# A change to a kernel

A Trainium2 kernel in Tile for eight cores. Each change is traced through the code before it is run; then its result is given, and at the end why.

## The inputs

From the reference program:

~~~python
kernel_name = 'mk_adaln_d1_jaxref_r8_531f03'
~~~

The reference program's inputs, by name, type and shape, before any split over the cores:

~~~text
L0_attn_x: bfloat16 [8, 512, 128]
L0_attn_ln1_g: bfloat16 [128]
L0_attn_ln1_b: bfloat16 [128]
L0_attn_ln2_g: bfloat16 [128]
L0_attn_ln2_b: bfloat16 [128]
L0_attn_att_time_mix: bfloat16 [1, 1, 128]
L0_attn_att_combined_mix: bfloat16 [1, 1, 128]
L0_attn_time_decay: bfloat16 [128]
L0_attn_time_first: bfloat16 [128]
L0_attn_Wk: bfloat16 [128, 128]
L0_attn_Wv: bfloat16 [128, 128]
L0_attn_Wr: bfloat16 [128, 128]
L0_attn_Wo: bfloat16 [128, 128]
L0_attn_ffn_time_mix: bfloat16 [1, 1, 128]
L0_attn_ffn_combined_mix: bfloat16 [1, 1, 128]
L0_attn_Fk: bfloat16 [512, 128]
L0_attn_Fv: bfloat16 [128, 512]
L0_attn_Fr: bfloat16 [128, 128]
L0_ffn_w_router: bfloat16 [16, 128]
L0_ffn_gate_up_proj: bfloat16 [16, 128, 512]
L0_ffn_down_proj: bfloat16 [16, 256, 128]
L0_ffn_w_gate: bfloat16 [256, 128]
L0_ffn_w_up: bfloat16 [256, 128]
L0_ffn_w_down: bfloat16 [128, 256]
L0_c: bfloat16 [8, 128]
L0_wmod: bfloat16 [128, 768]
~~~

## The kernel

This version passes the check below. Parts that the changes do not touch are left out, as marked.

~~~python
import math
import concourse.tile as tile
from concourse import bass, mybir
F32 = mybir.dt.float32
BF16 = mybir.dt.bfloat16
F16 = mybir.dt.float16
I32 = mybir.dt.int32
ALU = mybir.AluOpType
AF = mybir.ActivationFunctionType
AX = mybir.AxisListType
EPS = 1e-5
C = 128
T = 512
E = 16
CAP = 64
NDYN = 7
NST = E * CAP
NSLOT = NST + NDYN * CAP
NG = NST // 128
NGD = (NDYN + 1) // 2
LN2 = math.log(2.0)
SQC = math.sqrt(C)
# ... lines 23 to 26 left out
        self.n0, self.t0, self.c0 = ((0, 258), (258, 512))[k][0], ((0, 258), (258, 512))[k][1], (3, 2)[k]
        self.w0 = (self.t0 - self.n0) // self.c0
        self.pit = self.w0 + self.w0 % 2
        self.m0, self.m1 = ((0, 257), (257, 512))[k]
        self.ch2 = (((0, 86), (86, 86), (172, 85)), ((257, 128), (385, 127)))[k]
        self.f0, self.f1 = ((0, 256), (256, 512))[k]
# ... lines 33 to 37 left out
def _body(tc, ins, outs, dbg):
    nc = tc.nc
    V, S, G, PE = nc.vector, nc.scalar, nc.gpsimd, nc.tensor
    A, B = Piece(0), Piece(1)
    with (
        tc.tile_pool(name="const", bufs=1) as cp,
# ... lines 44 to 46 left out
    ):
        def ps(name, dt=F32):
            w = 512 if dt == F32 else 1024
            return pp.tile([128, w], dt, name=name, tag="ps")
        def ld(t, src):
            nc.sync.dma_start(out=t, in_=src)
        def row(n):
            src = ins[n]
            return src[None, :] if len(src.shape) == 1 else src[:, :] if len(src.shape) == 2 else src[0]
# ... lines 56 to 78 stand in the diff
        fv_raw = wp.tile([128, 512], BF16, name="fv_raw")
        ld(fv_raw[:], ins["L0_attn_Fv"][:, :])
        rt_raw = wp.tile([E, C], BF16, name="rt_raw")
        ld(rt_raw[:], ins["L0_ffn_w_router"][:, :])
# ... lines 83 to 85 left out
        ld(wg_raw[:], ins["L0_ffn_w_gate"].rearrange("(k p) c -> p k c", p=128))
        ld(wu_raw[:], ins["L0_ffn_w_up"].rearrange("(k p) c -> p k c", p=128))
        ld(wd_raw[:], ins["L0_ffn_w_down"][:, :])
        GU = wp.tile([128, E, 512], BF16, name="GU")
# ... lines 90 to 96 left out
        GUv = GU[:].rearrange("h e (t f k) -> h e t f k", t=2, k=2)
# ... lines 98 to 101 left out
        def warm(n, w=512):
            for _ in range(n):
                PE.matmul(pwarm[:, 0:w], lhsT=wtile[:, 0:128], rhs=wtile[:, 0:w], start=True, stop=True)
        idF = cp.tile([128, 128], F32, name="idF")
        idB = cp.tile([128, 128], BF16, name="idB")
        idH = cp.tile([128, 128], F16, name="idH")
        icen = cp.tile([128, 128], F32, name="icen")
        sm = cp.tile([128, 32], F32, name="sm")
        col = lambda i: sm[:, i : i + 1]
        mhalf = cp.tile([128, 4], F32, name="mhalf")
        cst = cp.tile([128, 3], F32, name="cst")
        lo = cp.tile([128, 2], F32, name="lo")
        ek = cp.tile([1, 132], F32, name="ek")
        scr = cp.tile([128, 2], F32, name="scr")
# ... lines 116 to 122 stand in the diff
        V.memset(mhalf[:], -0.5)
        V.memset(cst[:, 0:1], 127.0 * LN2)
        V.memset(cst[:, 1:2], SQB)
# ... lines 126 to 132 left out
        V.tensor_scalar(out=icen[:], in0=idF[:], scalar1=-1.0 / C, scalar2=None, op0=ALU.add)
        V.tensor_copy(idB[:], idF[:])
        hc, ss1, rs0, rs1, st0, mv0, xn = {}, {}, {}, {}, {}, {}, {}
        for p in (A, B):
            hc[p] = wp.tile([128, p.c0, C + 1], F32, name=f"hc{p.k}")
            G.memset(hc[p][:, :, C : C + 1], math.sqrt(C * EPS))
            ss1[p] = wp.tile([p.w0, p.c0], F32, name=f"ss1{p.k}")
            rs0[p] = wp.tile([p.w0, p.c0], F32, name=f"rs0{p.k}")
            rs1[p] = wp.tile([p.w0, p.c0], F32, name=f"rs1{p.k}")
            st0[p] = wp.tile([p.w0, p.c0, 6], F32, name=f"st0{p.k}")
            mv0[p] = wp.tile([p.w0, p.c0, 2], F32, name=f"mv0{p.k}")
            xn[p] = wp.tile([p.w0, p.c0, C], F32, name=f"xn{p.k}")
        xl = wp.tile([128, T + 2], F32, name="xl")
        x2 = wp.tile([128, T + 2], F32, name="x2")
        aa = wp.tile([128, T + 1], F32, name="aa")
        bb = wp.tile([128, T + 1], F32, name="bb")
        for t in (xl, x2):
            G.memset(t[:, 0:1], 0.0)
# ... lines 151 to 156 stand in the diff
        V.scalar_tensor_tensor(out=col(1), in0=col(0), scalar=1.0, in1=cc[:], op0=ALU.add, op1=ALU.mult)
        V.tensor_scalar(out=schl[:, 0:1], in0=col(1), scalar1=0.5, scalar2=None, op0=ALU.mult)
        V.scalar_tensor_tensor(out=schl[:, 1:2], in0=col(1), scalar=0.5, in1=schl[:, 0:1], op0=ALU.mult, op1=ALU.subtract)
        def modcol(dst, blk):
            for h in range(2):
                PE.matmul(dst, lhsT=wmod[:, blk * C : blk * C + C], rhs=schl[:, h : h + 1], start=(h == 0), stop=(h == 1))
        def modrow(dst, lo_, hi_):
            for h in range(2):
                PE.matmul(dst, lhsT=scB[:, h, :], rhs=wmod[:, lo_:hi_], start=(h == 0), stop=(h == 1))
# ... lines 166 to 169 left out
        sqd = wp.tile([128, C + 1], F32, name="sqd")
        def xT_in(p):
            pxt = ps("pxt", BF16)
            for j in range(p.c0):
                PE.transpose(out=pxt[:, j * p.pit : j * p.pit + p.w0], in_=xin[p][:, j, :], identity=idB[0 : p.w0, 0 : p.w0])
            S.copy(out=xT[:, p.n0 : p.t0].rearrange("c (p j) -> c p j", j=p.c0),
                   in_=pxt[:, 0 : p.pit * p.c0].rearrange("c (j p) -> c p j", j=p.c0)[:, 0 : p.w0, :])
        def x_stats(p):
# ... lines 178 to 181 left out
            G.tensor_scalar(out=rs0[p][:], in0=mv0[p][:, :, 1], scalar1=EPS, scalar2=None, op0=ALU.add)
            G.tensor_tensor(out=rs0[p][:], in0=rs0[p][:], in1=mhalf[0 : p.w0, 0 : p.c0], op=ALU.pow)
        def s_ln01(p):
            xv = xT[:, p.n0 : p.t0].rearrange("c (p j) -> c p j", j=p.c0)
            for j in range(p.c0):
                pt0 = ps("pt0")
                PE.matmul(pt0[0 : p.w0, 0:C], lhsT=xv[:, :, j], rhs=M[:], start=True, stop=True)
# ... lines 189 to 195 stand in the diff
            for j in range(p.c0):
                V.tensor_scalar(out=xn[p][:, j, :], in0=hc[p][0 : p.w0, j, 0:C], scalar1=rs1[p][:, j : j + 1], scalar2=None,
                                op0=ALU.mult)
                PE.transpose(out=pxl[p][:, j * p.w0 : (j + 1) * p.w0], in_=xn[p][:, j, :], identity=idF[0 : p.w0, 0 : p.w0])
        vc = cp.tile([128, 10], F32, name="vc")
        g1, b1, tm1, cm1, td, tf, g2, b2, tm2, cm2 = [vc[:, i : i + 1] for i in range(10)]
        def mixcoef(al, be, tm, cm, tmp):
            V.tensor_scalar(out=tmp, in0=tm, scalar1=-1.0, scalar2=1.0, op0=ALU.mult, op1=ALU.add)
            V.scalar_tensor_tensor(out=al, in0=cm, scalar=lo[:, 0:1], in1=tmp, op0=ALU.mult, op1=ALU.add)
            V.tensor_tensor(out=be, in0=cm, in1=lo[:, 1:2], op=ALU.mult)
        ed, eu = col(5), col(6)
        al1, be1, al2, be2 = col(8), col(9), col(10), col(11)
        g1s, g1t, b1t, g2s, g2t, b2t = col(20), col(14), col(15), col(24), col(16), col(17)
        am0 = wp.tile([128, T], F32, name="am0")
        axm = wp.tile([128, T], F32, name="axm")
        fm0 = wp.tile([128, T], F32, name="fm0")
        fxm = wp.tile([128, T], F32, name="fxm")
        def s_mixa(p):
            def o(ap):
                return ap.rearrange("c (p j) -> c p j", j=p.c0)
            src = pxl[p][:, 0 : p.t0 - p.n0].rearrange("c (j p) -> c p j", j=p.c0)
            S.activation(out=o(xl[:, 1 + p.n0 : 1 + p.t0]), in_=src, func=AF.Identity, scale=g1s, bias=b1)
            S.activation(out=o(am0[:, p.n0 : p.t0]), in_=src, func=AF.Identity, scale=g1t, bias=b1t)
        def s_mixb(xs_, m0, xm, al, be, a, b):
            V.scalar_tensor_tensor(out=m0[:, a:b], in0=xs_[:, a:b], scalar=al, in1=m0[:, a:b], op0=ALU.mult, op1=ALU.add)
            V.scalar_tensor_tensor(out=xm[:, a:b], in0=xs_[:, a + 2 : b + 2], scalar=be, in1=m0[:, a:b], op0=ALU.mult, op1=ALU.add)
        wT = cp.tile([128, 3, C], F32, name="wT")
        woT = cp.tile([128, C], F32, name="woT")
# ... lines 224 to 231 left out
        def kvr(p):
            a, b = p.m0, p.m1
            pkvr[p] = [ps("pk"), ps("pvv"), ps("pr")]
            for i, d in enumerate(pkvr[p]):
                PE.matmul(d[:, 0 : b - a], lhsT=wT[:, i, :], rhs=axm[:, a:b], start=True, stop=True)
        def k_exp(p):
            a, b = p.m0, p.m1
            S.activation(out=kk[:, a:b], in_=pkvr[p][0][:, 0 : b - a], func=AF.Relu, scale=-1.0, bias=cst[:, 2:3])
            S.activation(out=kk[:, a:b], in_=kk[:, a:b], func=AF.Exp, scale=-1.0, bias=cst[:, 2:3])
        def r_tanh(p):
            a, b = p.m0, p.m1
            S.activation(out=th[:, a:b], in_=pkvr[p][2][:, 0 : b - a], func=AF.Tanh, scale=0.5)
            G.tensor_scalar(out=th[:, a:b], in0=th[:, a:b], scalar1=1.0, scalar2=None, op0=ALU.add)
# ... lines 245 to 248 left out
        def t_kv(p):
            a, b = p.m0, p.m1
            V.tensor_tensor(out=kv[:, a:b], in0=kk[:, a:b], in1=pkvr[p][1][:, 0 : b - a], op=ALU.mult)
        def t_den(p):
            a, b = p.m0, p.m1
            scan(bb, kk, p)
            V.scalar_tensor_tensor(out=den[:, a:b], in0=kk[:, a:b], scalar=eu, in1=bb[:, a:b], op0=ALU.mult, op1=ALU.add)
            S.activation(out=r0[:, a:b], in_=den[:, a:b].bitcast(I32), func=AF.Exp, scale=-LN2 / 2.0**23, bias=cst[:, 0:1])
            G.tensor_tensor(out=th[:, a:b], in0=th[:, a:b], in1=r0[:, a:b], op=ALU.mult)
        def t_num(p):
            a, b = p.m0, p.m1
            scan(aa, kv, p)
            V.scalar_tensor_tensor(out=num[:, a:b], in0=kv[:, a:b], scalar=eu, in1=aa[:, a:b], op0=ALU.mult, op1=ALU.add)
        def t_t(p):
            a, b = p.m0, p.m1
            V.tensor_tensor(out=den[:, a:b], in0=den[:, a:b], in1=r0[:, a:b], op=ALU.mult)
            S.activation(out=den[:, a:b], in_=den[:, a:b], func=AF.Square, scale=SQA, bias=cst[:, 1:2])
        def t_sr(p):
            a, b = p.m0, p.m1
            V.tensor_tensor(out=num[:, a:b], in0=num[:, a:b], in1=th[:, a:b], op=ALU.mult)
        def t_z(p):
            a, b = p.m0, p.m1
            V.scalar_tensor_tensor(out=zz[:, a:b], in0=den[:, a:b], scalar=POLYC, in1=num[:, a:b], op0=ALU.add, op1=ALU.mult)
        ss2, rs2, px1, xn2, px2 = {}, {}, {}, {}, {}
        for p in (A, B):
            nch = len(p.ch2)
            ss2[p] = wp.tile([128, nch], F32, name=f"ss2{p.k}")
            rs2[p] = wp.tile([128, nch], F32, name=f"rs2{p.k}")
# ... lines 277 to 292 stand in the diff
                if j % 2:
                    S.activation(out=xn2[p][0:n, j, :], in_=px1[p][j][0:n, 0:C], func=AF.Copy, scale=rs2[p][0:n, j : j + 1])
                else:
                    V.tensor_scalar(out=xn2[p][0:n, j, :], in0=px1[p][j][0:n, 0:C], scalar1=rs2[p][0:n, j : j + 1], scalar2=None,
                                    op0=ALU.mult)
                PE.transpose(out=px2[p][:, s - p.m0 : s - p.m0 + n], in_=xn2[p][0:n, j, :], identity=idF[0:n, 0:n])
        def s_x2(p):
            w = p.m1 - p.m0
            S.activation(out=x2[:, 1 + p.m0 : 1 + p.m1], in_=px2[p][:, 0:w], func=AF.Identity, scale=g2s, bias=b2)
            S.activation(out=fm0[:, p.m0 : p.m1], in_=px2[p][:, 0:w], func=AF.Identity, scale=g2t, bias=b2t)
        def s_xm2(p):
            s_mixb(x2, fm0, fxm, al2, be2, p.f0, p.f1)
        fkvT = cp.tile([128, 8, C], F32, name="fkvT")
        frT = cp.tile([128, C], F32, name="frT")
        ga, gah, cb1 = col(21), col(22), col(23)
        kf = wp.tile([128, 4, T], F32, name="kf")
        th2 = wp.tile([128, T], F32, name="th2")
        xg = wp.tile([128, T], F32, name="xg")
        qq = wp.tile([128, T], F32, name="qq")
        xo = wp.tile([128, T], F32, name="xo")
        def fk(p, k):
# ... lines 314 to 316 left out
            S.activation(out=kf[:, k, a:b], in_=pfk[:, 0 : b - a], func=AF.Relu)
            (V if k % 2 else G).tensor_tensor(out=kf[:, k, a:b], in0=kf[:, k, a:b], in1=kf[:, k, a:b], op=ALU.mult)
        def fr(p):
            a, b = p.f0, p.f1
            prr = ps("prr")
            PE.matmul(prr[:, 0 : b - a], lhsT=frT[:], rhs=fxm[:, a:b], start=True, stop=True)
            S.activation(out=th2[:, a:b], in_=prr[:, 0 : b - a], func=AF.Tanh, scale=0.5)
# ... lines 324 to 335 stand in the diff
        CB = cp.tile([128, C], F32, name="CB")
        SB = cp.tile([128, C], BF16, name="SB")
        GB = cp.tile([128, C], F32, name="GB")
        mr = cp.tile([128, 384], F32, name="mr")
        mc = cp.tile([128, 3], F32, name="mc")
        ss3 = wp.tile([128, 4], F32, name="ss3")
        rs3 = wp.tile([128, 4], F32, name="rs3")
        hb = wp.tile([128, 4, C], BF16, name="hb")
        hb0 = wp.tile([128, 4, C], BF16, name="hb0")
# ... lines 345 to 374 stand in the diff
            pcu[p] = ps("pcum")
            o = pcu[p][:, 0 : 2 * E]
            b0 = 3 + 2 * p.k
            PE.matmul(o, lhsT=ltri[:], rhs=ohp[:, b0 * E : (b0 + 2) * E], start=True, stop=False)
            nd = 1 + 2 * p.k
            for d in range(1, nd + 1):
                PE.matmul(o, lhsT=onesB[:], rhs=ohp[:, (b0 - d) * E : (b0 - d + 2) * E], start=False, stop=(d == nd))
            S.activation(out=score[:, js], in_=mx[:, js], func=AF.Tanh, scale=0.5)
        def s_hb(p):
# ... lines 384 to 390 stand in the diff
        def s_pc(p):
            pc[p] = wp.tile([128, 2, E], F32, name=f"pc{p.k}")
            V.tensor_tensor(out=pc[p][:], in0=pcu[p][:, 0 : 2 * E].rearrange("p (j e) -> p j e", j=2), in1=e64[:], op=ALU.add)
        def s_hT(p):
            js = slice(2 * p.k, 2 * p.k + 2)
            pht = ps("pht", BF16)
# ... lines 397 to 400 left out
            xov = xo[:, p.f0 : p.f1].rearrange("c (p i) -> c p i", i=2)
# ... lines 402 to 404 left out
        def clamp_gate(eng, out, g, w, name):
# ... lines 406 to 408 left out
            eng.tensor_scalar(out=m[:], in0=m[:], scalar1=-1.0, scalar2=None, op0=ALU.add)
            eng.tensor_tensor(out=a[:], in0=g, in1=m[:], op=ALU.mult)
            eng.tensor_scalar(out=a[:], in0=a[:], scalar1=0.25, scalar2=None, op0=ALU.max)
# ... lines 412 to 588 stand in the diff
        V.tensor_tensor(out=gt[:, :, 0:NDYN], in0=pcnt[:, 0:E].unsqueeze(2).broadcast_to([128, E, NDYN]),
                        in1=thr[:].unsqueeze(1).broadcast_to([128, E, NDYN]), op=ALU.is_gt)
        V.tensor_reduce(out=ovf[:, 1 : 1 + E], in_=gt[:], axis=AX.X, op=ALU.add)
        s_pc(B)
        dd = wp.tile([128, E], F32, name="dd")
        V.tensor_tensor_scan(out=dd[:], data0=ones16[:], data1=ovf[:, 0:E], initial=float(E - 1), op0=ALU.mult, op1=ALU.add)
        af = wp.tile([128, 4, E], F32, name="af")
        for p in (A, B):
            js = slice(2 * p.k, 2 * p.k + 2)
            V.scalar_tensor_tensor(out=af[:, js, :], in0=pcu[p][:, 0 : 2 * E].rearrange("p (j e) -> p j e", j=2), scalar=float(CAP),
                                   in1=dd[:].unsqueeze(1).broadcast_to([128, 2, E]), op0=ALU.is_ge, op1=ALU.mult)
        for p in (A, B):
            js = slice(2 * p.k, 2 * p.k + 2)
            V.scalar_tensor_tensor(out=af[:, js, :], in0=af[:, js, :], scalar=float(CAP), in1=pc[p][:], op0=ALU.mult, op1=ALU.add)
        V.tensor_tensor(out=af[:], in0=af[:], in1=oh, op=ALU.mult)
# ... lines 604 to 634 stand in the diff
            PE.matmul(pus[:], lhsT=gudT[:, 2 + k, :], rhs=hT[:], start=True, stop=True)
# ... lines 636 to 684 stand in the diff
            for b in range(8):
                o = py[(b % 2) * 64 : (b % 2) * 64 + 64, (b // 2) * C : (b // 2) * C + C]
                for k in range(2):
# ... lines 688 to 709 stand in the diff
            for q, b in enumerate(bs):
                for k in range(2):
                    PE.matmul(py[0:CAP, q * C : q * C + C], lhsT=hm[:, k, NST + b * CAP : NST + b * CAP + CAP],
# ... lines 713 to 733 stand in the diff
            return
        with tc.collective(replica_groups=[list(range(8))], shared_outs=[every[0][:], every[1][:]], sems=2) as ccx:
            for h in range(2):
                ccx.remote_dma_broadcast_einops(every[h][:], ot[h][:], remote_sem=ccx.sems[h], repeat="R p f -> S p R f")
            for h in range(2):
                ccx.wait_inc(ccx.sems[h], 16, acquire=[every[h][:]])
        for h in range(2):
            nc.sync.dma_start(out=outs[0][:, h * 256 : h * 256 + 256, :].rearrange("r (p j) c -> p r (j c)", j=2), in_=every[h][:])
~~~

## The check

Each version is built for the chip and then run in the instruction-level simulator with its race detector on. The run must end, and the outputs must be finite and agree with the reference within bounds. A version can fail by a data race, a semaphore race, a deadlock, NaN or inf, wrong values, a read of memory that it has not written, or a refusal by the build. The simulator fills memory that was never written with NaN and refuses most reads of bytes that still belong to an earlier tile. Tile gives a tile its slot at its first write; tiles of one tag take their slots in the order in which the code first writes them, while other ready work may be reordered; a deadlock over slots is found when the kernel is built.

## Change 1, to the kernel above

~~~diff
--- before.py
+++ after.py
@@ -56,23 +56,25 @@
         cc = wp.tile([128, 1], BF16, name="cc")
         ld(cc[:], ins["L0_c"].rearrange("o c -> c o"))
         wmod = wp.tile([128, 6 * C], BF16, name="wmod")
-        ld(wmod[:], ins["L0_wmod"][:, :])
+        ld(wmod[:, 0 : 2 * C], ins["L0_wmod"][:, 0 : 2 * C])
         xin = {}
         for p in (A, B):
             xin[p] = wp.tile([p.w0, p.c0, C], BF16, name=f"xin{p.k}")
             ld(xin[p][:], ins["L0_attn_x"][0, p.n0 : p.t0].rearrange("(p j) c -> p j c", j=p.c0))
-        vecA = wp.tile([6, C], BF16, name="vecA")
-        for i, n in enumerate(["ln1_g", "ln1_b", "att_time_mix", "att_combined_mix", "time_decay", "time_first"]):
-            ld(vecA[i : i + 1, :], row("L0_attn_" + n))
+        vecA = wp.tile([4, C], BF16, name="vecA")
+        vecB = wp.tile([6, C], BF16, name="vecB")
         wraw = {}
         def ldw(n):
             wraw[n] = wp.tile([128, C], BF16, name="raw_" + n)
             ld(wraw[n][:], ins["L0_attn_" + n][:, :])
-        for n in ["Wk", "Wv", "Wr", "Wo"]:
+        for i, n in enumerate(["ln1_g", "ln1_b", "att_time_mix", "att_combined_mix"]):
+            ld(vecA[i : i + 1, :], row("L0_attn_" + n))
+        for n in ["Wk", "Wv", "Wr"]:
             ldw(n)
-        vecB = wp.tile([4, C], BF16, name="vecB")
-        for i, n in enumerate(["ln2_g", "ln2_b", "ffn_time_mix", "ffn_combined_mix"]):
+        for i, n in enumerate(["time_decay", "time_first", "ln2_g", "ln2_b", "ffn_time_mix", "ffn_combined_mix"]):
             ld(vecB[i : i + 1, :], row("L0_attn_" + n))
+        ldw("Wo")
+        ld(wmod[:, 2 * C :], ins["L0_wmod"][:, 2 * C :])
         fk_raw = wp.tile([128, 4, C], BF16, name="fk_raw")
         ld(fk_raw[:], ins["L0_attn_Fk"].rearrange("(k p) c -> p k c", p=128))
         ldw("Fr")
@@ -116,7 +118,7 @@
         V.memset(scr[:], 0.0)
         V.memset(idF[:], 1.0)
         V.memset(wtile[:], 0.0)
-        warm(8)
+        warm(5)
         S.activation(out=scr[:, 1:2], in_=scr[:, 0:1], func=AF.Tanh)
         G.affine_select(out=idF[:], in_=idF[:], pattern=[[-1, 128]], base=0, channel_multiplier=1,
                         compare_op=ALU.is_equal, fill=0.0)
@@ -151,6 +153,23 @@
             G.memset(t[:, T + 1 : T + 2], 0.0)
         G.memset(aa[:, 0:1], 0.0)
         G.memset(bb[:, 0:1], 0.0)
+        onesH = cp.tile([128, 128], F16, name="onesH")
+        thr = cp.tile([128, NDYN], F32, name="thr")
+        ones16 = cp.tile([128, E], F32, name="ones16")
+        gt = wp.tile([128, E, NDYN + 1], F32, name="gt")
+        ovf = wp.tile([128, 1 + E], F32, name="ovf")
+        iota_s = cp.tile([128, NSLOT], F16, name="iota_s")
+        slot_id = cp.tile([128, NG + NGD], F32, name="slot_id")
+        c14e = cp.tile([1, E], F32, name="c14e")
+        bidx = cp.tile([1, NDYN], F32, name="bidx")
+        ohp = wp.tile([128, 7 * E], BF16, name="ohp")
+        ltri = cp.tile([128, 128], BF16, name="ltri")
+        onesB = cp.tile([128, 128], BF16, name="onesB")
+        e64 = cp.tile([128, 2, E], F32, name="e64")
+        G.iota(iota_s[:], pattern=[[1, NSLOT]], base=0, channel_multiplier=0, allow_small_or_imprecise_dtypes=True)
+        G.memset(ohp[:, 0 : 3 * E], 0.0)
+        G.memset(onesB[:], 1.0)
+        G.iota(e64[:], pattern=[[0, 2], [CAP, E]], base=0, channel_multiplier=0, allow_small_or_imprecise_dtypes=True)
         schl = cp.tile([128, 2], BF16, name="schl")
         scB = cp.tile([128, 2, 128], BF16, name="scB")
         S.activation(out=col(0), in_=cc[:], func=AF.Tanh, scale=0.5)
@@ -189,7 +208,12 @@
                 V.scalar_tensor_tensor(out=hc[p][0 : p.w0, j, 0:C], in0=pt0[0 : p.w0, 0:C], scalar=rs0[p][:, j : j + 1],
                                        in1=SA[0 : p.w0, :], op0=ALU.mult, op1=ALU.add)
                 S.activation(out=sqd[0 : p.w0, :], in_=hc[p][0 : p.w0, j, :], func=AF.Square, accum_out=ss1[p][:, j : j + 1])
-                G.tensor_tensor(out=rs1[p][:, j : j + 1], in0=ss1[p][:, j : j + 1], in1=mhalf[0 : p.w0, 0:1], op=ALU.pow)
+                if j != 1 or p.c0 == 2:
+                    a = 0 if j == 0 else 1
+                    if p.c0 == 2 and j == 0:
+                        continue
+                    a = 0 if p.c0 == 2 else a
+                    G.tensor_tensor(out=rs1[p][:, a : j + 1], in0=ss1[p][:, a : j + 1], in1=mhalf[0 : p.w0, a : j + 1], op=ALU.pow)
         pxl = {}
         def s_xn(p):
             pxl[p] = ps("pxl")
@@ -277,16 +301,22 @@
             xn2[p] = wp.tile([128, nch, C], F32, name=f"xn2{p.k}")
         def eps_col(t, n, at):
             PE.matmul(t[0:n, at : at + 1], lhsT=ek[:, 0:n], rhs=ek[:, 128:129], start=True, stop=True)
-        def s_wo(p):
+        def s_wo_a(p):
             px1[p] = []
             for j, (s, n) in enumerate(p.ch2):
                 t = ps("px1")
                 px1[p].append(t)
                 eps_col(t, n, C)
                 PE.matmul(t[0:n, 0:C], lhsT=xl[:, 1 + s : 1 + s + n], rhs=icen[:], start=True, stop=False)
+        def s_wo_b(p):
+            for j, (s, n) in enumerate(p.ch2):
+                t = px1[p][j]
                 PE.matmul(t[0:n, 0:C], lhsT=zz[:, s : s + n], rhs=woT[:], start=False, stop=True)
                 S.activation(out=sqd[0:n, :], in_=t[0:n, 0 : C + 1], func=AF.Square, accum_out=ss2[p][0:n, j : j + 1])
-                G.tensor_tensor(out=rs2[p][0:n, j : j + 1], in0=ss2[p][0:n, j : j + 1], in1=mhalf[0:n, 0:1], op=ALU.pow)
+                if j == 0 and len(p.ch2) == 3:
+                    G.tensor_tensor(out=rs2[p][:, 0:1], in0=ss2[p][:, 0:1], in1=mhalf[:, 0:1], op=ALU.pow)
+            a = len(p.ch2) - 2
+            G.tensor_tensor(out=rs2[p][:, a:], in0=ss2[p][:, a:], in1=mhalf[:, 0:2], op=ALU.pow)
         def s_n2(p):
             px2[p] = ps("px2")
             for j, (s, n) in enumerate(p.ch2):
@@ -324,12 +354,15 @@
         def s_xg(p):
             a, b = p.f0, p.f1
             V.scalar_tensor_tensor(out=xg[:, a:b], in0=x2[:, 1 + a : 1 + b], scalar=ga, in1=xT[:, a:b], op0=ALU.mult, op1=ALU.add)
-        def s_fv(p):
+        pkv = {}
+        def fv(p, k):
             a, b = p.f0, p.f1
-            pkv = ps("pkv")
-            for k in range(4):
-                PE.matmul(pkv[:, 0 : b - a], lhsT=fkvT[:, 4 + k, :], rhs=kf[:, k, a:b], start=(k == 0), stop=(k == 3))
-            V.scalar_tensor_tensor(out=qq[:, a:b], in0=th2[:, a:b], scalar=1.0, in1=pkv[:, 0 : b - a], op0=ALU.add, op1=ALU.mult)
+            if k == 0:
+                pkv[p] = ps("pkv")
+            PE.matmul(pkv[p][:, 0 : b - a], lhsT=fkvT[:, 4 + k, :], rhs=kf[:, k, a:b], start=(k == 0), stop=(k == 3))
+        def s_xo(p):
+            a, b = p.f0, p.f1
+            V.scalar_tensor_tensor(out=qq[:, a:b], in0=th2[:, a:b], scalar=1.0, in1=pkv[p][:, 0 : b - a], op0=ALU.add, op1=ALU.mult)
             V.scalar_tensor_tensor(out=xo[:, a:b], in0=qq[:, a:b], scalar=gah, in1=xg[:, a:b], op0=ALU.mult, op1=ALU.add)
         rall = cp.tile([128, C + E], F32, name="rall")
         KE = cp.tile([128, E], F32, name="KE")
@@ -345,30 +378,28 @@
         lg = wp.tile([128, 4, E], F32, name="lg")
         mx = wp.tile([128, 4], F32, name="mx")
         score = wp.tile([128, 4], F32, name="score")
-        ohp = wp.tile([128, 7 * E], BF16, name="ohp")
         oh = ohp[:, 3 * E :].rearrange("p (j e) -> p j e", j=4)
-        ltri = cp.tile([128, 128], BF16, name="ltri")
-        onesB = cp.tile([128, 128], BF16, name="onesB")
-        e64 = cp.tile([128, 2, E], F32, name="e64")
         xoT = wp.tile([128, 4, C], F32, name="xoT")
         hT = wp.tile([128, T], BF16, name="hT")
         pc, pcu, regs = {}, {}, {}
-        def s_reg(p):
+        def s_reg_a(p):
+            for i in range(2):
+                regs[2 * p.k + i] = ps("reg3")
+                eps_col(regs[2 * p.k + i], 128, E + C)
+        def s_reg_b(p):
             xov = xo[:, p.f0 : p.f1].rearrange("c (p i) -> c p i", i=2)
             for i in range(2):
                 j = 2 * p.k + i
-                r = ps("reg3")
-                regs[j] = r
-                eps_col(r, 128, C)
-                PE.matmul(r[:, 0:C], lhsT=xov[:, :, i], rhs=rall[:, 0:C], start=True, stop=True)
-                PE.matmul(r[:, C + 1 : C + 1 + E], lhsT=xov[:, :, i], rhs=rall[:, C : C + E], start=True, stop=True)
-                S.activation(out=sqd[:, :], in_=r[:, 0 : C + 1], func=AF.Square, accum_out=ss3[:, j : j + 1])
-                G.tensor_tensor(out=rs3[:, j : j + 1], in0=ss3[:, j : j + 1], in1=mhalf[:, 0:1], op=ALU.pow)
+                r = regs[j]
+                PE.matmul(r[:, 0 : C + E], lhsT=xov[:, :, i], rhs=rall[:], start=True, stop=True)
+                S.activation(out=sqd[:, :], in_=r[:, E : E + C + 1], func=AF.Square, accum_out=ss3[:, j : j + 1])
+            js = slice(2 * p.k, 2 * p.k + 2)
+            G.tensor_tensor(out=rs3[:, js], in0=ss3[:, js], in1=mhalf[:, 0:2], op=ALU.pow)
         def s_route(p):
             js = slice(2 * p.k, 2 * p.k + 2)
             for i in range(2):
                 j = 2 * p.k + i
-                V.scalar_tensor_tensor(out=lg[:, j, :], in0=regs[j][:, C + 1 : C + 1 + E], scalar=rs3[:, j : j + 1], in1=KE[:],
+                V.scalar_tensor_tensor(out=lg[:, j, :], in0=regs[j][:, 0:E], scalar=rs3[:, j : j + 1], in1=KE[:],
                                        op0=ALU.mult, op1=ALU.add)
             V.tensor_reduce(out=mx[:, js], in_=lg[:, js, :], axis=AX.X, op=ALU.max)
             V.tensor_tensor(out=oh[:, js, :], in0=lg[:, js, :], in1=mx[:, js].unsqueeze(2).broadcast_to([128, 2, E]), op=ALU.is_equal)
@@ -384,7 +415,7 @@
             js = slice(2 * p.k, 2 * p.k + 2)
             for i in range(2):
                 j = 2 * p.k + i
-                V.scalar_tensor_tensor(out=hb0[:, j, :], in0=regs[j][:, 0:C], scalar=rs3[:, j : j + 1], in1=CB[:],
+                V.scalar_tensor_tensor(out=hb0[:, j, :], in0=regs[j][:, E : E + C], scalar=rs3[:, j : j + 1], in1=CB[:],
                                        op0=ALU.mult, op1=ALU.mult)
                 G.tensor_tensor(out=hb[:, j, :], in0=hb0[:, j, :], in1=SB[:], op=ALU.add)
             G.tensor_scalar(out=score[:, js], in0=score[:, js], scalar1=0.5, scalar2=0.5, op0=ALU.mult, op1=ALU.add)
@@ -412,177 +443,183 @@
             eng.tensor_tensor(out=out, in0=a[:], in1=m[:], op=ALU.mult)
         pca = ps("pca")
         modcol(pca[:, 0:1], 1)
-        V.tensor_copy(scB[:], schl[:].unsqueeze(2).broadcast_to([128, 2, 128]))
         V.tensor_scalar(out=col(2), in0=pca[:, 0:1], scalar1=1.0, scalar2=None, op0=ALU.add)
         V.tensor_scalar(out=gI[:], in0=icen[:], scalar1=col(2), scalar2=None, op0=ALU.mult)
         xT_in(A)
+        V.tensor_copy(scB[:], schl[:].unsqueeze(2).broadcast_to([128, 2, 128]))
         pM = ps("pM")
         PE.matmul(pM[:, 0:128], lhsT=icen[:], rhs=gI[:], start=True, stop=True)
         S.copy(out=M[:], in_=pM[:, 0:128])
+        x_stats(A)
         psa = ps("psa")
         modrow(psa[:, 0:128], 0, 128)
         S.activation(out=SA[:], in_=psa[:, 0:128], func=AF.Copy, scale=1.0, accum_out=col(3))
-        x_stats(A)
+        xT_in(B)
+        x_stats(B)
         V.tensor_scalar(out=col(4), in0=col(3), scalar1=1.0 / C, scalar2=None, op0=ALU.mult)
         V.tensor_scalar(out=SA[:], in0=SA[:], scalar1=col(4), scalar2=None, op0=ALU.subtract)
-        warm(1)
+        for p in (A, B):
+            G.memset(ss2[p][:], 1.0)
+        warm(2)
         s_ln01(A)
-        xT_in(B)
-        x_stats(B)
-        warm(2)
         pva = ps("pva", BF16)
-        PE.transpose(out=pva[:, 0:6], in_=vecA[:], identity=idB[0:6, 0:6])
-        s_xn(A)
-        V.tensor_copy(vc[:, 0:6], pva[:, 0:6])
+        PE.transpose(out=pva[:, 0:4], in_=vecA[:], identity=idB[0:4, 0:4])
+        s_ln01(B)
+        V.tensor_copy(vc[:, 0:4], pva[:, 0:4])
         V.tensor_scalar(out=g1s, in0=g1, scalar1=SQC, scalar2=None, op0=ALU.mult)
         V.tensor_tensor(out=b1t, in0=b1, in1=tm1, op=ALU.mult)
         V.tensor_tensor(out=g1t, in0=g1s, in1=tm1, op=ALU.mult)
-        s_ln01(B)
         mixcoef(al1, be1, tm1, cm1, col(12))
+        pw = ps("pw", BF16)
+        for i, n in enumerate(["Wk", "Wv", "Wr"]):
+            PE.transpose(out=pw[:, i * C : i * C + C], in_=wraw[n][:], identity=idB[:])
+        S.copy(out=wT[:], in_=pw[:, 0 : 3 * C].rearrange("p (a c) -> p a c", a=3))
+        warm(2)
+        s_xn(A)
         s_mixa(A)
-        pw = ps("pw", BF16)
-        for i, n in enumerate(["Wk", "Wv", "Wr", "Wo"]):
-            PE.transpose(out=pw[:, i * C : i * C + C], in_=wraw[n][:], identity=idB[:])
+        warm(3)
         s_xn(B)
-        S.copy(out=wT[:], in_=pw[:, 0 : 3 * C].rearrange("p (a c) -> p a c", a=3))
         s_mixb(xl, am0, axm, al1, be1, A.m0, A.m1)
+        s_mixa(B)
+        G.memset(ltri[:], 1.0)
+        G.affine_select(out=ltri[:], in_=ltri[:], pattern=[[1, 128]], base=0, channel_multiplier=-1,
+                        compare_op=ALU.is_gt, fill=0.0)
+        G.tensor_copy(idH[:], idB[:])
+        G.memset(onesH[:], 1.0)
+        G.iota(thr[:], pattern=[[CAP, NDYN]], base=CAP, channel_multiplier=0, allow_small_or_imprecise_dtypes=True)
+        G.memset(ones16[:], 1.0)
+        G.memset(gt[:, :, NDYN : NDYN + 1], -1.0)
+        G.memset(ovf[:, 0:1], 0.0)
+        G.iota(slot_id[:], pattern=[[128, NG + NGD]], base=0, channel_multiplier=1, allow_small_or_imprecise_dtypes=True)
+        G.iota(c14e[:], pattern=[[1, E]], base=-(E - 2), channel_multiplier=0, allow_small_or_imprecise_dtypes=True)
+        G.iota(bidx[:], pattern=[[1, NDYN]], base=0, channel_multiplier=0, allow_small_or_imprecise_dtypes=True)
+        pvb = ps("pvb", BF16)
+        PE.transpose(out=pvb[:, 0:6], in_=vecB[:], identity=idB[0:6, 0:6])
+        PE.transpose(out=pvb[:, 16 : 16 + C], in_=wraw["Wo"][:], identity=idB[:])
+        kvr(A)
+        V.tensor_copy(vc[:, 4:10], pvb[:, 0:6])
         S.activation(out=col(7), in_=td, func=AF.Exp)
+        s_mixb(xl, am0, axm, al1, be1, B.m0, B.m1)
+        k_exp(A)
         S.activation(out=ed, in_=col(7), func=AF.Exp, scale=-1.0)
         S.activation(out=eu, in_=tf, func=AF.Exp)
-        warm(3)
-        kvr(A)
-        s_mixa(B)
-        k_exp(A)
-        s_mixb(xl, am0, axm, al1, be1, B.m0, B.m1)
+        kvr(B)
         r_tanh(A)
-        kvr(B)
         t_kv(A)
-        t_den(A)
         k_exp(B)
-        S.activation(out=woT[:], in_=pw[:, 3 * C : 4 * C], func=AF.Copy, scale=0.5, accum_out=col(18))
-        t_num(A)
-        r_tanh(B)
-        t_t(A)
-        t_kv(B)
-        t_sr(A)
-        V.tensor_scalar(out=col(19), in0=col(18), scalar1=1.0 / C, scalar2=None, op0=ALU.mult)
-        V.tensor_scalar(out=woT[:], in0=woT[:], scalar1=col(19), scalar2=None, op0=ALU.subtract)
-        t_z(A)
+        pmc = ps("pmc")
+        for i, blk in enumerate((2, 3, 4)):
+            modcol(pmc[:, i : i + 1], blk)
         pf = ps("pf", BF16)
         for k in range(4):
             PE.transpose(out=pf[:, k * C : k * C + C], in_=fk_raw[:, k, :], identity=idB[:])
+        t_den(A)
+        r_tanh(B)
+        S.activation(out=woT[:], in_=pvb[:, 16 : 16 + C], func=AF.Copy, scale=0.5, accum_out=col(18))
         for k in range(4):
             PE.transpose(out=pf[:, 512 + k * C : 512 + k * C + C], in_=fv_raw[:, k * C : k * C + C], identity=idB[:])
-        pvb = ps("pvb", BF16)
-        PE.transpose(out=pvb[:, 0:4], in_=vecB[:], identity=idB[0:4, 0:4])
-        PE.transpose(out=pvb[:, 16 : 16 + C], in_=wraw["Fr"][:], identity=idB[:])
-        pmc = ps("pmc")
-        for i, blk in enumerate((2, 3, 4)):
-            modcol(pmc[:, i : i + 1], blk)
+        t_num(A)
+        t_t(A)
+        V.tensor_scalar(out=col(19), in0=col(18), scalar1=1.0 / C, scalar2=None, op0=ALU.mult)
+        t_kv(B)
+        t_sr(A)
+        V.tensor_scalar(out=woT[:], in0=woT[:], scalar1=col(19), scalar2=None, op0=ALU.subtract)
+        V.tensor_copy(mc[:], pmc[:, 0:3])
+        s_wo_a(A)
+        t_z(A)
+        clamp_gate(G, ga, mc[:, 0:1], 1, "ga")
         warm(3)
-        s_wo(A)
+        s_wo_b(A)
         t_den(B)
-        S.copy(out=fkvT[:, 0:4, :], in_=pf[:, 0:512].rearrange("p (a c) -> p a c", a=4))
-        t_num(B)
-        s_n2(A)
-        t_t(B)
-        V.tensor_copy(vc[:, 6:10], pvb[:, 0:4])
         V.tensor_scalar(out=g2s, in0=g2, scalar1=SQC, scalar2=None, op0=ALU.mult)
         V.tensor_tensor(out=b2t, in0=b2, in1=tm2, op=ALU.mult)
         V.tensor_tensor(out=g2t, in0=g2s, in1=tm2, op=ALU.mult)
+        S.copy(out=fkvT[:, 0:4, :], in_=pf[:, 0:512].rearrange("p (a c) -> p a c", a=4))
+        t_num(B)
+        mixcoef(al2, be2, tm2, cm2, col(13))
+        warm(2)
+        s_n2(A)
+        t_t(B)
+        s_x2(A)
         t_sr(B)
+        pfr = ps("pfr", BF16)
+        PE.transpose(out=pfr[:, 0:C], in_=wraw["Fr"][:], identity=idB[:])
+        s_wo_a(B)
         t_z(B)
-        s_x2(A)
-        V.tensor_copy(mc[:], pmc[:, 0:3])
-        mixcoef(al2, be2, tm2, cm2, col(13))
-        V.tensor_copy(frT[:], pvb[:, 16 : 16 + C])
-        warm(3)
-        s_wo(B)
-        clamp_gate(G, ga, mc[:, 0:1], 1, "ga")
+        warm(2)
+        s_wo_b(B)
+        s_xm2(A)
+        V.tensor_copy(frT[:], pfr[:, 0:C])
+        S.copy(out=fkvT[:, 4:8, :], in_=pf[:, 512:1024].rearrange("p (a c) -> p a c", a=4))
         G.tensor_scalar(out=gah, in0=ga, scalar1=0.5, scalar2=None, op0=ALU.mult)
         G.tensor_scalar(out=cb1, in0=mc[:, 2:3], scalar1=1.0, scalar2=None, op0=ALU.add)
-        s_xm2(A)
         fk(A, 0)
         fk(A, 1)
         s_n2(B)
-        S.copy(out=fkvT[:, 4:8, :], in_=pf[:, 512:1024].rearrange("p (a c) -> p a c", a=4))
         fk(A, 2)
         fk(A, 3)
+        fr(A)
         s_x2(B)
-        fr(A)
+        s_xg(A)
+        fv(A, 0)
+        fv(A, 1)
         s_xm2(B)
-        s_xg(A)
-        pmr = ps("pmr")
-        modrow(pmr[:, 0:384], 384, 768)
-        S.copy(out=mr[:], in_=pmr[:, 0:384])
-        fk(B, 0)
-        fk(B, 1)
-        s_fv(A)
-        fk(B, 2)
-        fk(B, 3)
-        fr(B)
-        s_xg(B)
+        wrB = cp.tile([128, E], BF16, name="wrB")
+        wrs = cp.tile([128, E], F32, name="wrs")
+        sbc = cp.tile([128, 2, 128], BF16, name="sbc")
+        sbhl = cp.tile([128, 2], BF16, name="sbhl")
+        gudT = cp.tile([128, 6, C], BF16, name="gudT")
         pg = ps("pg", BF16)
         PE.transpose(out=pg[:, 768 : 768 + E], in_=rt_raw[:], identity=idB[0:E, 0:E])
         for k in range(2):
             PE.transpose(out=pg[:, k * C : k * C + C], in_=wg_raw[:, k, :], identity=idB[:])
             PE.transpose(out=pg[:, 256 + k * C : 256 + k * C + C], in_=wu_raw[:, k, :], identity=idB[:])
             PE.transpose(out=pg[:, 512 + k * C : 512 + k * C + C], in_=wd_raw[:, k * C : k * C + C], identity=idB[:])
-        wrB = cp.tile([128, E], BF16, name="wrB")
+        fk(B, 0)
+        fk(B, 1)
         V.tensor_copy(wrB[:], pg[:, 768 : 768 + E])
-        wrs = cp.tile([128, E], F32, name="wrs")
         V.tensor_scalar(out=wrs[:], in0=wrB[:], scalar1=cb1, scalar2=SQC, op0=ALU.mult, op1=ALU.mult)
-        G.tensor_copy(SB[:], mr[:, 0:128])
-        G.tensor_scalar(out=CB[:], in0=mr[:, 128:256], scalar1=1.0, scalar2=SQC, op0=ALU.add, op1=ALU.mult)
-        sbc = cp.tile([128, 2, 128], BF16, name="sbc")
-        sbhl = cp.tile([128, 2], BF16, name="sbhl")
+        S.copy(out=gudT[:], in_=pg[:, 0:768].rearrange("p (a c) -> p a c", a=6))
+        pmr = ps("pmr")
+        modrow(pmr[:, 0:384], 384, 768)
+        S.copy(out=mr[:], in_=pmr[:, 0:384])
+        fv(A, 2)
+        fv(A, 3)
+        fk(B, 2)
+        s_xo(A)
+        G.tensor_copy(rall[:, E : E + C], icen[:])
         G.tensor_copy(sbhl[:, 0:1], mc[:, 1:2])
         G.tensor_tensor(out=sbhl[:, 1:2], in0=mc[:, 1:2], in1=sbhl[:, 0:1], op=ALU.subtract)
         G.tensor_copy(sbc[:], sbhl[:].unsqueeze(2).broadcast_to([128, 2, 128]))
-        G.tensor_copy(rall[:, 0:C], icen[:])
+        fk(B, 3)
+        fr(B)
         prc = ps("prc")
         PE.matmul(prc[:, 0:E], lhsT=icen[:], rhs=wrs[:], start=True, stop=True)
-        V.tensor_copy(rall[:, C : C + E], prc[:, 0:E])
+        V.tensor_copy(rall[:, 0:E], prc[:, 0:E])
+        s_xg(B)
         pke = ps("pke")
         PE.matmul(pke[:, 0:E], lhsT=sbc[:, 0, :], rhs=wrB[:], start=True, stop=False)
         PE.matmul(pke[:, 0:E], lhsT=sbc[:, 1, :], rhs=wrB[:], start=False, stop=True)
         V.tensor_copy(KE[:], pke[:, 0:E])
-        gudT = cp.tile([128, 6, C], BF16, name="gudT")
-        S.copy(out=gudT[:], in_=pg[:, 0:768].rearrange("p (a c) -> p a c", a=6))
-        G.memset(ohp[:, 0 : 3 * E], 0.0)
-        G.memset(ltri[:], 1.0)
-        G.affine_select(out=ltri[:], in_=ltri[:], pattern=[[1, 128]], base=0, channel_multiplier=-1,
-                        compare_op=ALU.is_gt, fill=0.0)
-        G.memset(onesB[:], 1.0)
-        G.iota(e64[:], pattern=[[0, 2], [CAP, E]], base=0, channel_multiplier=0, allow_small_or_imprecise_dtypes=True)
-        s_reg(A)
-        s_fv(B)
+        G.tensor_copy(SB[:], mr[:, 0:128])
+        G.tensor_scalar(out=CB[:], in0=mr[:, 128:256], scalar1=1.0, scalar2=SQC, op0=ALU.add, op1=ALU.mult)
+        s_reg_a(A)
+        fv(B, 0)
+        fv(B, 1)
+        s_reg_b(A)
+        s_reg_a(B)
+        fv(B, 2)
+        fv(B, 3)
+        s_xo(B)
         s_route(A)
         s_hb(A)
         s_pc(A)
-        G.tensor_copy(idH[:], idB[:])
-        onesH = cp.tile([128, 128], F16, name="onesH")
-        G.memset(onesH[:], 1.0)
-        thr = cp.tile([128, NDYN], F32, name="thr")
-        G.iota(thr[:], pattern=[[CAP, NDYN]], base=CAP, channel_multiplier=0, allow_small_or_imprecise_dtypes=True)
-        ones16 = cp.tile([128, E], F32, name="ones16")
-        G.memset(ones16[:], 1.0)
-        gt = wp.tile([128, E, NDYN + 1], F32, name="gt")
-        G.memset(gt[:, :, NDYN : NDYN + 1], -1.0)
-        ovf = wp.tile([128, 1 + E], F32, name="ovf")
-        G.memset(ovf[:, 0:1], 0.0)
-        s_reg(B)
+        warm(2)
+        s_reg_b(B)
         S.activation(out=scr[:, 1:2], in_=scr[:, 0:1], func=AF.Silu)
         s_hT(A)
+        warm(2)
         s_route(B)
-        iota_s = cp.tile([128, NSLOT], F16, name="iota_s")
-        slot_id = cp.tile([128, NG + NGD], F32, name="slot_id")
-        c14e = cp.tile([1, E], F32, name="c14e")
-        bidx = cp.tile([1, NDYN], F32, name="bidx")
-        G.iota(iota_s[:], pattern=[[1, NSLOT]], base=0, channel_multiplier=0, allow_small_or_imprecise_dtypes=True)
-        G.iota(slot_id[:], pattern=[[128, NG + NGD]], base=0, channel_multiplier=1, allow_small_or_imprecise_dtypes=True)
-        G.iota(c14e[:], pattern=[[1, E]], base=-(E - 2), channel_multiplier=0, allow_small_or_imprecise_dtypes=True)
-        G.iota(bidx[:], pattern=[[1, NDYN]], base=0, channel_multiplier=0, allow_small_or_imprecise_dtypes=True)
         pcnt = ps("pcnt")
         for j in range(4):
             PE.matmul(pcnt[:, 0:E], lhsT=onesB[:], rhs=oh[:, j, :], start=(j == 0), stop=(j == 3))
@@ -604,31 +641,29 @@
         dest = wp.tile([128, 4], F32, name="dest")
         V.tensor_reduce(out=dest[:], in_=af[:], axis=AX.X, op=ALU.add)
         inc = wp.tile([1, E], F32, name="inc")
-        G.tensor_tensor(out=inc[:], in0=dd[0:1, :], in1=ovf[0:1, 1 : 1 + E], op=ALU.add)
-        G.tensor_tensor(out=inc[:], in0=inc[:], in1=c14e[:], op=ALU.add)
         ebc = wp.tile([1, NDYN, E], F32, name="ebc")
         ebf = wp.tile([1, NDYN], F32, name="ebf")
         ebi = wp.tile([1, 8], I32, name="ebi")
         P = wp.tile([128, 4, NSLOT], BF16, name="P")
         RNG = ((0, 512), (512, 1024), (1024, NSLOT))
+        xs = wp.tile([128, NSLOT], BF16, name="xs")
+        dg = wp.tile([128, 4, 128], F16, name="dg")
+        db = wp.tile([128, T], F16, name="db")
+        hms = wp.tile([128, 2, T], BF16, name="hms")
+        PT = wp.tile([128, NG + NGD, T], BF16, name="PT")
+        hm = wp.tile([128, 2, NSLOT], BF16, name="hm")
+        ys = wp.tile([128, NG + NGD, C], BF16, name="ys")
         def s_P(r):
             a, b = RNG[r]
             for j in range(4):
                 V.tensor_scalar(out=P[:, j, a:b], in0=iota_s[:, a:b], scalar1=dest[:, j : j + 1], scalar2=score[:, j : j + 1],
                                 op0=ALU.is_equal, op1=ALU.mult)
-        xs = wp.tile([128, NSLOT], BF16, name="xs")
         def s_disp(r):
             a, b = RNG[r]
             pxs = ps("pxs")
             for j in range(4):
                 PE.matmul(pxs[:, 0 : b - a], lhsT=hb[:, j, :], rhs=P[:, j, a:b], start=(j == 0), stop=(j == 3))
             S.copy(out=xs[:, a:b], in_=pxs[:, 0 : b - a])
-        s_P(0)
-        s_hb(B)
-        s_hT(B)
-        dg = wp.tile([128, 4, 128], F16, name="dg")
-        db = wp.tile([128, T], F16, name="db")
-        hms = wp.tile([128, 2, T], BF16, name="hms")
         def s_shared(k):
             pgs, pus = ps("pgs"), ps("pus")
             PE.matmul(pgs[:], lhsT=gudT[:, k, :], rhs=hT[:], start=True, stop=True)
@@ -636,49 +671,27 @@
             sg = wp.tile([128, T], BF16, name="sgs", bufs=2)
             S.activation(out=sg[:], in_=pgs[:], func=AF.Silu)
             return sg, pus
-        sh0 = s_shared(0)
-        s_disp(0)
-        for j in range(4):
-            V.tensor_scalar(out=dg[:, j, :], in0=idH[:], scalar1=dest[:, j : j + 1], scalar2=None, op0=ALU.mult)
-        pdb = ps("pdb")
-        for j in range(4):
-            PE.matmul(pdb[:, j * 128 : j * 128 + 128], lhsT=onesH[:], rhs=dg[:, j, :], start=True, stop=True)
-        S.copy(out=db[:], in_=pdb[:])
-        V.tensor_tensor(out=hms[:, 0, :], in0=sh0[0][:], in1=sh0[1][:], op=ALU.mult)
-        s_P(1)
-        PT = wp.tile([128, NG + NGD, T], BF16, name="PT")
-        pool_g = (0, 2, 4, 6, 8)
+        def s_hms(k, sh):
+            V.tensor_tensor(out=hms[:, k, :], in0=sh[0][:], in1=sh[1][:], op=ALU.mult)
         def s_PT(eng, g):
             eng.tensor_scalar(out=PT[:, g, :], in0=db[:], scalar1=slot_id[:, g : g + 1], scalar2=None, op0=ALU.is_equal)
-        for g in pool_g:
-            s_PT(G, g)
-        clamp_gate(G, GB[:], mr[:, 256:384], 128, "gb")
-        V.tensor_tensor(out=ebc[:], in0=inc[:].unsqueeze(1).broadcast_to([1, NDYN, E]),
-                        in1=bidx[:].unsqueeze(2).broadcast_to([1, NDYN, E]), op=ALU.is_le)
-        V.tensor_reduce(out=ebf[:], in_=ebc[:], axis=AX.X, op=ALU.add)
-        V.tensor_scalar(out=ebi[:, 0:NDYN], in0=ebf[:], scalar1=float(E - 1), scalar2=None, op0=ALU.min)
-        s_P(2)
-        s_disp(1)
-        hm = wp.tile([128, 2, NSLOT], BF16, name="hm")
-        ys = wp.tile([128, NG + NGD, C], BF16, name="ys")
         ev = None
-        def s_gu(r):
+        def s_gu(r, k):
             nb = 8 if r < 2 else NDYN
             w = nb * CAP
             base = r * 512
-            for k in range(2):
-                pgg, puu = ps("pgg"), ps("puu")
-                for t, pt in ((0, pgg), (1, puu)):
-                    for b in range(nb):
-                        if r < 2:
-                            lhs = GUv[:, r * 8 + b, t, :, k]
-                        else:
-                            lhs = GUv[:, bass.ds(ev[b], 1), t, :, k].rearrange("h o f -> h (o f)")
-                        PE.matmul(pt[:, b * CAP : b * CAP + CAP], lhsT=lhs, rhs=xs[:, base + b * CAP : base + b * CAP + CAP],
-                                  start=True, stop=True)
-                sge = wp.tile([128, 512], BF16, name="sge", bufs=2)
-                S.activation(out=sge[:, 0:w], in_=pgg[:, 0:w], func=AF.Silu)
-                V.tensor_tensor(out=hm[:, k, base : base + w], in0=sge[:, 0:w], in1=puu[:, 0:w], op=ALU.mult)
+            pgg, puu = ps("pgg"), ps("puu")
+            for t, pt in ((0, pgg), (1, puu)):
+                for b in range(nb):
+                    if r < 2:
+                        lhs = GUv[:, r * 8 + b, t, :, k]
+                    else:
+                        lhs = GUv[:, bass.ds(ev[b], 1), t, :, k].rearrange("h o f -> h (o f)")
+                    PE.matmul(pt[:, b * CAP : b * CAP + CAP], lhsT=lhs, rhs=xs[:, base + b * CAP : base + b * CAP + CAP],
+                              start=True, stop=True)
+            sge = wp.tile([128, 512], BF16, name="sge", bufs=2)
+            S.activation(out=sge[:, 0:w], in_=pgg[:, 0:w], func=AF.Silu)
+            V.tensor_tensor(out=hm[:, k, base : base + w], in0=sge[:, 0:w], in1=puu[:, 0:w], op=ALU.mult)
         def s_dn(r):
             py = ps("py")
             base = r * 512
@@ -688,22 +701,69 @@
                     PE.matmul(o, lhsT=hm[:, k, base + b * CAP : base + b * CAP + CAP], rhs=DN[:, r * 8 + b, k, :],
                               start=(k == 0), stop=(k == 1))
             S.copy(out=ys[:, r * 4 : r * 4 + 4, :], in_=py[:].rearrange("p (a c) -> p a c", a=4))
-        s_gu(0)
+        pout = []
+        def s_comb(j, gs, first, last):
+            if first:
+                pout.append(ps("pout"))
+                for k in range(2):
+                    PE.matmul(pout[j][:, 0:C], lhsT=hms[:, k, j * 128 : j * 128 + 128], rhs=gudT[:, 4 + k, :], start=(k == 0), stop=False)
+            for i, g in enumerate(gs):
+                n = 64 if (g == NG + NGD - 1 and NDYN % 2) else 128
+                PE.matmul(pout[j][:, 0:C], lhsT=PT[0:n, g, j * 128 : j * 128 + 128], rhs=ys[0:n, g, :], start=False,
+                          stop=(last and i == len(gs) - 1))
+        pool_g = (0, 2, 4, 6, 8)
+        dve_g = (1, 3, 5, 7, 9, 10, 11)
+        warm(3)
+        s_P(0)
+        G.tensor_tensor(out=inc[:], in0=dd[0:1, :], in1=ovf[0:1, 1 : 1 + E], op=ALU.add)
+        G.tensor_tensor(out=inc[:], in0=inc[:], in1=c14e[:], op=ALU.add)
+        s_hT(B)
+        sh0 = s_shared(0)
+        s_disp(0)
+        for j in range(4):
+            V.tensor_scalar(out=dg[:, j, :], in0=idH[:], scalar1=dest[:, j : j + 1], scalar2=None, op0=ALU.mult)
+        s_P(1)
+        V.tensor_tensor(out=ebc[:], in0=inc[:].unsqueeze(1).broadcast_to([1, NDYN, E]),
+                        in1=bidx[:].unsqueeze(2).broadcast_to([1, NDYN, E]), op=ALU.is_le)
+        V.tensor_reduce(out=ebf[:], in_=ebc[:], axis=AX.X, op=ALU.add)
+        V.tensor_scalar(out=ebi[:, 0:NDYN], in0=ebf[:], scalar1=float(E - 1), scalar2=None, op0=ALU.min)
+        pdb = ps("pdb")
+        for j in range(4):
+            PE.matmul(pdb[:, j * 128 : j * 128 + 128], lhsT=onesH[:], rhs=dg[:, j, :], start=True, stop=True)
+        S.copy(out=db[:], in_=pdb[:])
+        s_disp(1)
+        s_hms(0, sh0)
+        s_P(2)
+        for g in pool_g:
+            s_PT(G, g)
+        clamp_gate(G, GB[:], mr[:, 256:384], 128, "gb")
+        s_gu(0, 0)
+        s_gu(0, 1)
+        s_PT(V, 1)
         s_disp(2)
+        s_gu(1, 0)
+        s_gu(1, 1)
+        s_PT(V, 3)
+        s_dn(0)
         sh1 = s_shared(1)
-        V.tensor_tensor(out=hms[:, 1, :], in0=sh1[0][:], in1=sh1[1][:], op=ALU.mult)
-        s_gu(1)
-        s_dn(0)
+        s_hms(1, sh1)
         ev = nc.values_load_multi_w_load_instructions(
             ebi[0:1, 0:NDYN], engines=[mybir.EngineType.PE], min_val=0, max_val=E - 1,
             skip_runtime_bounds_check_because="block experts are clamped to the expert range")
         if isinstance(ev, tuple):
             ev = ev[-1]
-        s_gu(2)
+        s_gu(2, 0)
         s_dn(1)
-        for g in range(NG + NGD):
-            if g not in pool_g:
-                s_PT(V, g)
+        s_PT(V, 5)
+        s_PT(V, 7)
+        s_gu(2, 1)
+        for g in (9, 10, 11):
+            s_PT(V, g)
+        ot = [wp.tile([128, 2 * C], BF16, name=f"ot{h}") for h in range(2)]
+        otf = wp.tile([128, 4, C], F32, name="otf")
+        every = [wp.tile([128, 8, 2 * C], BF16, name=f"every{h}") for h in range(2)]
+        for j in range(4):
+            s_comb(j, range(4), True, False)
         for par in range(2):
             bs = list(range(par, NDYN, 2))
             py = ps("pyd")
@@ -713,21 +773,14 @@
                               rhs=DN[:, bass.ds(ev[b], 1), k, :].rearrange("p o c -> p (o c)"), start=(k == 0), stop=(k == 1))
             (S.copy if par else V.tensor_copy)(out=ys[par * 64 : par * 64 + 64, NG : NG + len(bs), :],
                    in_=py[0:CAP, 0 : len(bs) * C].rearrange("p (a c) -> p a c", c=C))
-        ot = [wp.tile([128, 2 * C], BF16, name=f"ot{h}") for h in range(2)]
-        otf = wp.tile([128, 2 * C], F32, name="otf")
-        every = [wp.tile([128, 8, 2 * C], BF16, name=f"every{h}") for h in range(2)]
+        for j in range(4):
+            s_comb(j, range(4, NG), False, False)
         for h in range(2):
             for i in range(2):
                 j = 2 * h + i
-                pout = ps("pout")
-                o = pout[:, 0:C]
-                for k in range(2):
-                    PE.matmul(o, lhsT=hms[:, k, j * 128 : j * 128 + 128], rhs=gudT[:, 4 + k, :], start=(k == 0), stop=False)
-                for g in range(NG + NGD):
-                    n = 64 if (g == NG + NGD - 1 and NDYN % 2) else 128
-                    PE.matmul(o, lhsT=PT[0:n, g, j * 128 : j * 128 + 128], rhs=ys[0:n, g, :], start=False, stop=(g == NG + NGD - 1))
-                V.tensor_tensor(out=otf[:, i * C : i * C + C], in0=o, in1=GB[:], op=ALU.mult)
-                V.tensor_tensor(out=ot[h][:, i * C : i * C + C], in0=otf[:, i * C : i * C + C], in1=xoT[:, j, :], op=ALU.add)
+                s_comb(j, range(NG, NG + NGD), False, True)
+                V.tensor_tensor(out=otf[:, j, :], in0=pout[j][:, 0:C], in1=GB[:], op=ALU.mult)
+                V.tensor_tensor(out=ot[h][:, i * C : i * C + C], in0=otf[:, j, :], in1=xoT[:, j, :], op=ALU.add)
         ms.__exit__(None, None, None)
         if dbg is not None:
             dbg(locals())
~~~

### Trace

1. Hunks in order.
   - Loads: `wmod` arrives in two halves. `vecA` becomes [4, C], `vecB` becomes [6, C], and `Wo` is loaded after `vecB`.
   - `warm(8)` becomes `warm(5)`.
   - Constants (`onesH`, `thr`, `gt`, `ovf`, `iota_s`, `ohp`, `ltri`, `e64` and others) are declared early, and some are filled early.
   - `s_ln01`: the `rs1` powers are grouped.
   - `s_wo` splits into `s_wo_a` and `s_wo_b`, with the `rs2` powers grouped.
   - `s_fv` splits into `fv` and `s_xo`, with tile `pkv[p]`.
   - `s_reg` splits. The column layout of `regs` becomes router 0:16, hidden 16:144, eps column 144.
   - `s_route` and `s_hb` take the new columns.
   - The main sequence is reordered.
   - The tail: helpers `s_hms`, `s_gu(r, k)` and `s_comb` appear, four `pout` tiles are held, and `otf` becomes [128, 4, C].

2. Loads. `modcol(pca[:, 0:1], 1)` reads `wmod` columns 128:256, and `modrow(psa[:, 0:128], 0, 128)` reads 0:128. Both lie in the first half, 0:256. Blocks 2, 3, 4 and columns 384:768 lie in the second half, written by `ld(wmod[:, 2 * C :], ...)`. The `vc` order is g1, b1, tm1, cm1, td, tf, g2, b2, tm2, cm2. `vecA` fills 0:4 and `vecB` fills 4:10, with time_decay first. The names match.

3. Are any `rs1` columns skipped? For A (c0 = 3): j=0 gives a=0 and writes 0:1, j=1 fails the `if`, and j=2 gives a=1 and writes 1:3. For B (c0 = 2): j=0 continues, and j=1 sets a=0 and writes 0:2. All columns are covered, and `mhalf` has 4 columns.

4. `rs2` reads whole 128-row columns although the accumulator writes only 86 or 85 rows for A. `G.memset(ss2[p][:], 1.0)` for both pieces precedes `s_wo_b`, so the other rows hold 1.0. For A, column 0 is taken at j=0 and columns 1:3 at the end. For B, a=0 and columns 0:2 are taken. Complete.

5. Accumulation bits in `px1`: the eps matmul starts at column 128, then the `xl` matmul starts on 0:128, then `zz` adds with start=False. Each tile is its own bank, and only columns 0:128 accumulate. By the Trainium skill's PSUM page, a starting matmul clears bits and not data, so column 128 keeps eps. In `regs`, eps goes to column 144 and the later start writes 0:144, leaving column 144 as data. The square reads 16:145, which is 129 columns, matching `sqd`.

6. PSUM slots. The `bufs` of the tag and the home of `pwarm` are in left-out lines.
   - After `kvr(B)`, `pvb` and at most six k/v/r tiles are live. Their readers `k_exp`, `r_tanh`, `t_kv` and the `woT` activation need no later tile to free them.
   - At the combine, four `pout` tiles are held and two `pyd` tiles come between. Each `pyd` is emptied by a copy that does not need `pout`.
   - No cycle shows.

7. Tail masks. `s_PT` covers 0, 2, 4, 6, 8 on G and 1, 3, 5, 7, 9, 10, 11 on V, which is twelve, equal to NG + NGD = 8 + 4. `s_comb` reads groups 0–3 after `s_dn(0)`, 4–7 after `s_dn(1)`, and 8–11 after both `pyd` copies. For g = 11, n = 64, and only par 0 fills that group. Closed.

8. Who writes `hb`? `s_hb(p)` writes `hb0[:, j, :]`, then `G.tensor_tensor(out=hb[:, j, :], ...)` for j = 2k and 2k+1, and finally maps `score[:, js]` by 0.5·x + 0.5. For A this is j = 0, 1; for B it is j = 2, 3. The old sequence has `s_hb(A)` after `s_route(A)`, and `s_hb(B)` between `s_P(0)` and `s_hT(B)`.

9. Is `s_hb(B)` called in the new version? The hunk at 604 removes `-        s_P(0)`, `-        s_hb(B)` and `-        s_hT(B)`. The new sequence after the helpers reads `warm(3)`, `s_P(0)`, two G lines for `inc`, `s_hT(B)`, `sh0 = s_shared(0)`, `s_disp(0)`. No `s_hb(B)` stands there. The main hunk has `s_route(A)`, `s_hb(A)`, `s_pc(A)`, `warm(2)`, `s_reg_b(B)`, the Silu, `s_hT(A)`, `warm(2)`, `s_route(B)`, then `pcnt`. The unchanged lines 589 to 603 are printed whole and hold only `s_pc(B)`.

10. Could a left-out line make up for it? The bodies of `s_route` and `s_pc` are printed and write no `hb`. Some lines of `s_hT` are left out, but the old code called `s_hb(A)` and `s_hb(B)` separately before each `s_hT`, and the new code still does so for A. `s_disp` only reads `hb`. No early memset of `hb` is added. The bytes `hb[:, 2:4, :]` therefore have no writer anywhere in the printed code.

11. Readers. `s_disp(0)` runs `lhsT=hb[:, j, :]` for j = 0..3, and trips j = 2 and 3 read unwritten bytes. `s_hT(B)`, which allocates `pht` for piece B, comes sooner, though its exact read is in left-out lines. The tile has its slot from A's writes, so the read reaches memory that was filled but never written. The B half of `score` also stays a raw tanh, a lesser consequence.

12. Weighing. The missing `s_hb(B)` is certain on every schedule, since nothing orders or supplies a write that does not exist. It is met in the dispatch stage, before any output. The forecast is a failure by reading never-written bytes of `hb`. A report of the same fault as NaN is the nearest alternative. No earlier race or deadlock is expected from the printed lines.

Verdict before the run: it reads memory that it has not written, or goes out of bounds (chance of passing: 3 in 100).

### Result

The version produced NaN or inf.

~~~text
concourse.bass_interp.WorkerFailure: Worker process crashed during simulation: 1 (exit code 1), 2 (exit code 1), 3 (exit code 1), 4 (exit code 1), 5 (exit code 1), 6 (exit code 1), 7 (exit code 1), 8 (exit code 1)
Worker 1 raised bass_rust.NonfiniteError: pht_732 has 32768 nan elements, 100%
(The other workers' errors are in this exception's `raised`, and on stderr.)
~~~

## Trying a fix

Steps 9 and 11 found it: `s_hb(B)` is missing. `pht_732` is likely B's `pht`; 32768 equals 128 × 256, the columns of two transposes, all NaN from `hb[:, 2:4, :]`. Calling it before `s_P(0)` also maps B's `score` before `P` reads it.

~~~diff
--- before.py
+++ after.py
@@ -715,4 +715,5 @@
         dve_g = (1, 3, 5, 7, 9, 10, 11)
         warm(3)
+        s_hb(B)
         s_P(0)
         G.tensor_tensor(out=inc[:], in0=dd[0:1, :], in1=ovf[0:1, 1 : 1 + E], op=ALU.add)
~~~

Both halves of `hb` and `score` now have their writes before every reader. The call holds `regs[2]` and `regs[3]` a little longer, beside two `pcum` tiles and `pcnt`: five live tiles, so a slot deadlock looks unlikely. `P` for range 0 now takes the mapped score for B, unlike the old order, which should only bring it closer to the sigmoid. A fault later in the combine stage could still have been hidden. Chance of passing: 90 in 100.

The patched version passed the check.

The pass confirms that the missing call was the fault. The patched version was not run on a chip. The patch cures it and keeps the rest of the change. With it, `s_P(0)` waits for the `score` map of piece B. The first kernel had `s_P(0)` ahead of that map and passed too, so the run does not prove the earlier place necessary. That `pht_732` is B's `pht` rests on left-out lines.

## Why change 1 failed

A helper split per piece must be called for each piece before its first reader. The rule comes from the code: Tile orders the accesses that are written, and cannot supply a write that no line makes. Before the change the call `s_hb(B)` ahead of `s_hT(B)` protected these bytes.

On a chip the code itself shows harm: the B half of `hb` would be whatever SBUF held, and the B half of `score` would stay a raw tanh, so the outputs for those tokens would be wrong. Not run.

The trace in hindsight. Steps 8 to 11 found the fault. The run reported it as NaN, which step 12 named only as "the nearest alternative".

False words: step 12, "It is met in the dispatch stage": the message names `pht`, the tile of `s_hT`, which is called before `s_disp(0)`. Steps 1 and 2, "two halves" and "first half, 0:256": `wmod` has 768 columns, so the first load is a third.

Step 11's second fault, raw tanh in `score`, is gone in the patched version for all three ranges of `P`. The first kernel had it in `s_P(0)` alone and still passed, so the bounds of the check did not catch it there. The patched version, which differs by one line, also closes the slot doubt of step 6, which rested on left-out lines, for the build and the simulator.

To carry over. When a change reorders a long sequence of per-piece helper calls, list every removed call and find its new place for each piece, before its first reader.
